# A change to a kernel

A Trainium2 kernel in Tile. Each change is traced through the code before it is run; then its result is given, and at the end why.

## The kernel

This version passes the check below. Parts that the changes do not touch are left out, as marked.

~~~python
from contextlib import ExitStack
import concourse.bass as bass
import concourse.tile as tile
from concourse import mybir
from concourse._compat import with_exitstack
# ... lines 6 to 11 stand in the diff
P = 128
HEADS = 16
HD = 64
EMB = 128
INNER = HEADS * HD
NC = INNER // P
DH = 341
FCH = [(0, 128), (128, 128), (256, 85)]
W = 32
NW = P // W
EPS = 1e-5
NEG = -1e30
LAG_PV = 2
LAG_T = 3
NVEC = 9
@with_exitstack
def body(ctx: ExitStack, tc: tile.TileContext, a, out: bass.AP):
    nc = tc.nc
    x = a["x"]
    B, S, _ = x.shape
    L = a["wqkv"].shape[0]
# ... lines 33 to 39 stand in the diff
    vp = stage1.enter_context(tc.tile_pool(name="vp", bufs=8))
    atp = stage1.enter_context(tc.tile_pool(name="atp", bufs=9))
    psum = stage1.enter_context(tc.tile_pool(name="psum", bufs=2, space=bass.MemoryType.PSUM))
    def pst(tag, bufs=2):
        return psum.tile([P, 512], F32, tag=tag, name=f"ps_{tag}", bufs=bufs)
    def tmpt(n=S):
        return tmp.tile([P, n], F32, tag="tmp", name="tmp_t")
    mm = nc.tensor.matmul
    ident = const.tile([P, P], F32, tag="ident", name="ident")
    make_identity(nc, ident)
    avg = const.tile([P, P], F32, tag="avg", name="avg")
    nc.vector.memset(avg, 1.0 / EMB)
    hsel = const.tile([P, 2], F32, tag="hsel", name="hsel")
    nc.vector.memset(hsel, 0.0)
    nc.vector.memset(hsel[0:HD, 0:1], 1.0)
    nc.vector.memset(hsel[HD:P, 1:2], 1.0)
    tabs = const.tile([P, NT, 4, HD], F32, tag="tabs", name="tabs")
    band = const.tile([P, 2, 2 * W], BF16, tag="band", name="band")
    ident16 = const.tile([P, P], BF16, tag="ident16", name="ident16")
    vecs = const.tile([P, L, NVEC], F32, tag="vecs", name="vecs")
# ... lines 60 to 73 stand in the diff
        xc = tmpt()
        nc.vector.tensor_tensor(xc, inT, mean[:, :S], ALU.subtract)
        sq = tmpt()
        nc.scalar.activation(sq, xc, AF.Square)
        var = pst("proj")
        for t in range(NT):
            mm(var[:, t : t + 1], lhsT=sq[:, t * P : (t + 1) * P], rhs=avg[:, 0:1], start=True, stop=True)
        rs = small.tile([P, NT], F32, tag="rs", name="rs")
        nc.vector.tensor_scalar(rs, var[:, 0:NT], EPS, None, ALU.add)
        nc.scalar.activation(rs, rs, AF.Sqrt)
        nc.vector.reciprocal(rs, rs)
        bc = pst("proj")
        for t in range(NT):
            nc.tensor.transpose(bc[:, t * P : (t + 1) * P], rs[:, t : t + 1].to_broadcast([P, P]), ident)
        nc.vector.tensor_tensor(outT, xc, bc[:, :S], ALU.mult)
        if g is not None:
            nc.vector.tensor_scalar(outT, outT, g, b, ALU.mult, ALU.add)
    def v_tile(xT_cols, wv, rows):
        vt = vp.tile([P, HEADS, HD + 1], F32, tag="v", name="v_t")
        nc.gpsimd.memset(vt[0:rows, :, HD : HD + 1], 1.0)
        for j in range(2):
            pv = pst("proj")
            mm(pv[0:rows, :], lhsT=xT_cols, rhs=wv[:, j * 512 : (j + 1) * 512], start=True, stop=True)
            dst = vt[0:rows, j * 8 : (j + 1) * 8, 0:HD]
            src = pv[0:rows, :].rearrange("p (h d) -> p h d", d=HD)
            if j == 0:
                nc.scalar.copy(dst, src)
            else:
                nc.vector.tensor_copy(dst, src)
        return vt
    def normalise(o):
        ov = o[:, 0 : 2 * (HD + 1)].rearrange("p (h d) -> p h d", d=HD + 1)
        rden = small.tile([P, 2, 1], F32, tag="rden", name="rden")
        nc.vector.reciprocal(rden, ov[:, :, HD : HD + 1])
        on = small.tile([P, 2, HD], F32, tag="on", name="on")
        nc.vector.tensor_tensor(on, ov[:, :, 0:HD], rden.to_broadcast([P, 2, HD]), ALU.mult)
        return on
    def attention(softmax, pv, side, first=()):
        items = [(c, t) for c in range(NC) for t in range(NT)]
        n = len(items)
        probs, ons, attnT = {}, {}, []
        at = None
        done = 0
        for k in range(n + LAG_T):
            if k < n:
                probs[k] = softmax(*items[k])
            if k < len(first):
                first[k]()
            while done < len(side) and done * n < (k + 1) * len(side):
                side[done]()
                done += 1
            if 0 <= k - LAG_PV < n:
                ons[k - LAG_PV] = normalise(pv(*items[k - LAG_PV], probs.pop(k - LAG_PV)))
            if k >= LAG_T:
                c, t = items[k - LAG_T]
                if t == 0:
                    at = pst("at", 1)
                nc.tensor.transpose(
                    at[:, t * P : (t + 1) * P], ons.pop(k - LAG_T).rearrange("p h d -> p (h d)"), ident
                )
                if t == NT - 1:
                    ac = atp.tile([P, S], F32, tag="attnT", name="attnT")
                    nc.vector.tensor_copy(ac, at[:, :S])
                    attnT.append(ac)
        return attnT
    def project_out(attnT, wo_):
        y = pst("proj")
        for c in range(NC):
            mm(y[:, :S], lhsT=wo_[:, c, :], rhs=attnT[c], start=(c == 0), stop=(c == NC - 1))
        return y
    with tc.tile_pool(name="s1", bufs=1) as s1, tc.tile_pool(name="s1r", bufs=3) as s1r:
        wq = s1.tile([P, INNER], F32, tag="wq", name="wq")
        wk = s1.tile([P, INNER], F32, tag="wk", name="wk")
        wv = s1.tile([P, INNER], F32, tag="wv", name="wv")
        wr = s1.tile([P, NC, EMB], F32, tag="wr", name="wr")
        emask = s1.tile([P, NT, S], F32, tag="emask", name="emask")
        xr = [s1.tile([P, NT, EMB], F32, tag=f"xr{b}", name=f"xr{b}") for b in range(B)]
        for b in range(B):
            nc.sync.dma_start(out=xr[b], in_=x[b].rearrange("(t p) e -> p t e", p=P))
        for t_, n_ in ((wv, "wv"), (wq, "wq"), (wk, "wk")):
            nc.scalar.dma_start(out=t_, in_=a[n_])
        nc.sync.dma_start(out=emask, in_=a["emask"])
        nc.sync.dma_start(out=wr, in_=a["wr"].rearrange("(c p) e -> p c e", p=P))
        nc.sync.dma_start(out=vecs, in_=a["vecs"])
        nc.sync.dma_start(out=band, in_=a["band"])
        nc.sync.dma_start(out=ident16, in_=a["ident16"])
        nc.sync.dma_start(out=tabs, in_=a["tabs"])
        x0T, xnT = [], []
        for b in range(B):
            xp = pst("pt")
            for t in range(NT):
                nc.tensor.transpose(xp[:, t * P : (t + 1) * P], xr[b][:, t, :], ident)
            xt = s1.tile([P, S], F32, tag=f"x0T{b}", name=f"x0T{b}")
            nc.scalar.copy(xt, xp[:, :S])
            x0T.append(xt)
        for b in range(B):
            xn = s1.tile([P, S], F32, tag=f"xnT{b}", name=f"xnT{b}")
            layernorm(x0T[b], xn)
            xnT.append(xn)
        def s1_v(b):
            return [v_tile(xnT[b][:, t * P : (t + 1) * P], wv, P) for t in range(NT)]
        def s1_qk(b, c):
            cols = slice(c * P, (c + 1) * P)
            qp = pst("proj")
            mm(qp[:, :S], lhsT=wq[:, cols], rhs=xnT[b], start=True, stop=True)
            qT = s1r.tile([P, S], F32, tag="qT", name="qT")
            nc.scalar.activation(qT, qp[:, :S], AF.Copy, scale=0.125)
            kp = pst("proj")
            mm(kp[:, :S], lhsT=wk[:, cols], rhs=xnT[b], start=True, stop=True)
            kT = s1r.tile([P, S], F32, tag="kT", name="kT")
            nc.scalar.copy(kT, kp[:, :S])
            return qT, kT
        ready = {0: (s1_v(0), {0: s1_qk(0, 0)})}
        for b in range(B):
            vts, qk = ready.pop(b)
            def softmax(c, t, qk=qk):
                qT, kT = qk[c]
                pr = s1r.tile([P, 2, S], F32, tag="pr", name="pr")
                nm = small.tile([P, 2], F32, tag="nm", name="nm")
                for h in range(2):
                    rows = slice(h * HD, (h + 1) * HD)
                    sc = pst("sc")
                    mm(sc[:, :S], lhsT=qT[rows, t * P : (t + 1) * P], rhs=kT[rows, :], start=True, stop=True)
                    nc.vector.tensor_reduce(nm[:, h : h + 1], sc[:, :S], AX.X, ALU.max, negate=True)
                    nc.scalar.activation(pr[:, h, :], sc[:, :S], AF.Exp, bias=nm[:, h : h + 1])
                return pr
            def pv(c, t, pr, vts=vts):
                o = pst("o", 1)
                pts = []
                for h in range(2):
                    pt = pst("pt")
                    for kt in range(NT):
                        nc.tensor.transpose(pt[:, kt * P : (kt + 1) * P], pr[:, h, kt * P : (kt + 1) * P], ident)
                    ptm = s1r.tile([P, S], F32, tag="ptm", name="ptm")
                    nc.vector.tensor_tensor(ptm, pt[:, :S], emask[:, t, :], ALU.mult)
                    pts.append(ptm)
                for h in range(2):
                    for kt in range(NT):
                        mm(
                            o[:, h * (HD + 1) : (h + 1) * (HD + 1)],
                            lhsT=pts[h][:, kt * P : (kt + 1) * P],
                            rhs=vts[kt][:, 2 * c + h, :],
                            start=(kt == 0),
                            stop=(kt == NT - 1),
                        )
                return o
            def step_qk(b_, c_, into):
                into[c_] = s1_qk(b_, c_)
            nothing = lambda: None
            side = []
            for c in range(1, NC):
                side += [lambda c=c, b=b, qk=qk: step_qk(b, c, qk)] + [nothing] * (NT - 1)
            if b + 1 < B:
                nxt = {}
                def step_next(b=b, nxt=nxt):
                    ready[b + 1] = (s1_v(b + 1), nxt)
                    step_qk(b + 1, 0, nxt)
                side += [step_next]
            side += [nothing] * (NC * NT - len(side))
            attnT = attention(softmax, pv, side)
# ... lines 234 to 287 stand in the diff
            scales.unsqueeze(1).to_broadcast([P, NT, 4 * HD]),
# ... lines 289 to 384 stand in the diff
                    )
# ... lines 386 to 461 stand in the diff
            g = tmpt()
            nc.scalar.activation(g[0:fn, :], gp[0:fn, 0, :], AF.Gelu, bias=vecs[0:fn, i, 6 + f : 7 + f])
            u = tmpt()
# ... lines 465 to 488 stand in the diff
        op = one_t()
        for t in range(NT):
            nc.tensor.transpose(op[:, t * P : (t + 1) * P], fin[:, t * P : (t + 1) * P], ident)
        ot = tmpt()
        nc.scalar.copy(ot, op[:, :S])
        nc.sync.dma_start(
            out=out[b].rearrange("(t p) e -> p t e", p=P),
            in_=ot.rearrange("p (t e) -> p t e", e=EMB),
        )
def _constants(n):
    import ml_dtypes
    import numpy as np
    f = np.float32
    half = np.arange(0, HD, 2, dtype=f)
    inv_freq = (f(1.0) / np.power(f(10000.0), half / f(HD))).astype(f)
    t = np.arange(n, dtype=f)
    freqs = (t[:, None] * inv_freq[None, :]).astype(f)
    base = ((half + f(0.4 * HD)) / f(1.4 * HD)).astype(f)
    power = (t - f(n // 2)) / f(W // 2)
    scale = np.power(base[None, :], power[:, None]).astype(f)
    cos, sin = np.cos(freqs), np.sin(freqs)
    inv = (f(1.0) / scale).astype(f)
    nt = n // P
    def by_token(lo, hi):
        return np.concatenate([lo, hi], 1).astype(f).reshape(nt, P, HD).transpose(1, 0, 2)
    tabs = np.stack(
        [
            by_token(cos * scale, cos * scale) * f(8.0),
            by_token(-sin * scale, sin * scale) * f(8.0),
            by_token(cos * inv, cos * inv),
            by_token(-sin * inv, sin * inv),
        ],
        axis=2,
    )
    q = np.arange(W)[:, None]
    k = np.arange(2 * W)[None, :] - W
    seen = (q >= k) & (q <= k + W)
    other = np.tile(np.where(seen, 0.0, NEG), (P // W, 1))
    first = other.copy()
    first[0:W] = np.where(seen & (k >= 0), 0.0, NEG)
    band = np.stack([first, other], 1).astype(ml_dtypes.bfloat16)
    key = np.arange(P)[:, None, None, None] + P * np.arange(nt)[None, None, :, None]
    qry = P * np.arange(nt)[None, :, None, None] + np.arange(P)[None, None, None, :]
    emask = np.where(key > qry, np.exp(-50.0), 1.0).astype(f).reshape(P, nt, n)
    ident16 = np.eye(P).astype(ml_dtypes.bfloat16)
    return {"tabs": tabs, "band": band, "emask": emask, "ident16": ident16}
def kernel(**inputs):
    import numpy as np
    import concourse.bacc as bacc
    from concourse.bass_utils import run_bass_kernel_spmd
    g = {k: np.asarray(v) for k, v in inputs.items()}
    x = g["L0_attn_x"]
    n_layers = g["L0_ffn_Wqkv"].shape[0]
    vecs = np.zeros((P, n_layers, NVEC), np.float32)
    for j, name in ((0, "L0_ffn_ln_g"), (1, "L0_ffn_ln_b"), (2, "L0_ffn_b2")):
        vecs[:, :, j] = g[name].T
    for half in range(2):
        for c, (f0, fn) in enumerate(FCH):
            vecs[:fn, :, 3 + 3 * half + c] = g["L0_ffn_b1"][:, half * DH + f0 : half * DH + f0 + fn].T
    qs, ks = g["L0_ffn_q_scale"], g["L0_ffn_k_scale"]
    swap = lambda s: np.roll(s, -(HD // 2), axis=1)
    scales = np.concatenate([qs, swap(qs), ks, swap(ks)], 1)
    arrays = {
        "x": x,
        "wq": g["L0_attn_Wq"],
        "wk": g["L0_attn_Wk"],
        "wv": g["L0_attn_Wv"],
        "wr": g["L0_attn_Wr"],
        "wqkv": g["L0_ffn_Wqkv"],
        "wo": g["L0_ffn_Wo"],
        "w1": g["L0_ffn_W1"],
        "w2": g["L0_ffn_W2"],
        "vecs": vecs,
        "scales": scales,
        **_constants(x.shape[1]),
    }
    arrays = {k: np.ascontiguousarray(v) for k, v in arrays.items()}
    nc = bacc.Bacc("TRN2", target_bir_lowering=False, num_devices=1)
    aps = {
        k: nc.dram_tensor(f"in_{k}_dram", v.shape, mybir.dt.from_np(v.dtype), kind="ExternalInput").ap()
# ... lines 569 to 575 left out
~~~

## The check

Each version is built for the chip and then run in the instruction-level simulator with its race detector on. The run must end, and the outputs must be finite and agree with the reference within bounds. A version can fail by a data race, a semaphore race, a deadlock, NaN or inf, wrong values, a read of memory that it has not written, or a refusal by the build. The simulator fills memory that was never written with NaN and refuses most reads of bytes that still belong to an earlier tile. Tile gives a tile its slot at its first write; tiles of one tag take their slots in the order in which the code first writes them, while other ready work may be reordered; a deadlock over slots is found when the kernel is built.

## Change 1, to the kernel above

~~~diff
--- before.py
+++ after.py
@@ -6,6 +6,7 @@
 from concourse.masks import make_identity
 F32 = mybir.dt.float32
 BF16 = mybir.dt.bfloat16
+I32 = mybir.dt.int32
 AF = mybir.ActivationFunctionType
 ALU = mybir.AluOpType
 AX = mybir.AxisListType
@@ -33,7 +34,7 @@
     NT = S // P
     const = ctx.enter_context(tc.tile_pool(name="const", bufs=1))
     res = ctx.enter_context(tc.tile_pool(name="res", bufs=1))
-    wts = ctx.enter_context(tc.tile_pool(name="wts", bufs=2))
+    wts = ctx.enter_context(tc.tile_pool(name="wts", bufs=1))
     tmp = ctx.enter_context(tc.tile_pool(name="tmp", bufs=7))
     small = ctx.enter_context(tc.tile_pool(name="small", bufs=4))
     stage1 = ExitStack()
@@ -60,14 +61,6 @@
     x1T = [res.tile([P, S], F32, tag=f"x1T{b}", name=f"x1T{b}") for b in range(B)]
     def new_xT():
         return res.tile([P, S], F32, tag="xT", name="xT", bufs=B + 1)
-    def load_attn_weights(i):
-        w = wts.tile([P, 3 * INNER], F32, tag="wqkv", name=f"wqkv{i}")
-        for j in range(3):
-            nc.sync.dma_start(
-                out=w[:, j * INNER : (j + 1) * INNER],
-                in_=a["wqkv"][i, :, j * INNER : (j + 1) * INNER],
-            )
-        return w
     def layernorm(inT, outT, g=None, b=None):
         mean = pst("proj")
         mm(mean[:, :S], lhsT=avg, rhs=inT, start=True, stop=True)
@@ -234,54 +227,52 @@
             y = project_out(attnT, wr)
             nc.vector.tensor_tensor(x1T[b], y[:, :S], x0T[b], ALU.add)
     stage1.close()
-    s2 = ctx.enter_context(tc.tile_pool(name="s2", bufs=2))
-    wts2 = ctx.enter_context(tc.tile_pool(name="wts2", bufs=2))
+    s2 = ctx.enter_context(tc.tile_pool(name="s2", bufs=1))
     ps = ctx.enter_context(tc.tile_pool(name="ps2", bufs=1, space=bass.MemoryType.PSUM))
-    def load_other_weights(i):
-        o = wts2.tile([P, NC, EMB], F32, tag="wo", name=f"wo{i}")
+    def load_part(i, j):
+        w = wts.tile([P, INNER], F32, tag=f"w{j}", name=f"w{j}_{i}")
+        nc.sync.dma_start(out=w, in_=a["wqkv"][i, :, j * INNER : (j + 1) * INNER])
+        return w
+    def load_wo(i):
+        o = wts.tile([P, NC, EMB], F32, tag="wo", name=f"wo{i}")
         nc.sync.dma_start(out=o, in_=a["wo"][i].rearrange("(c p) e -> p c e", p=P))
-        w1 = wts2.tile([P, 2 * DH], F32, tag="w1", name=f"w1_{i}")
+        return o
+    def load_ffn(i):
+        w1 = wts.tile([P, 2 * DH], F32, tag="w1", name=f"w1_{i}")
         nc.sync.dma_start(out=w1, in_=a["w1"][i])
-        w2 = wts2.tile([P, len(FCH), EMB], F32, tag="w2", name=f"w2_{i}")
+        w2 = wts.tile([P, len(FCH), EMB], F32, tag="w2", name=f"w2_{i}")
         for f, (f0, fn) in enumerate(FCH):
             nc.sync.dma_start(out=w2[0:fn, f, :], in_=a["w2"][i, f0 : f0 + fn, :])
-        return o, w1, w2
-    def wide(tag, bufs):
-        return ps.tile([P, 2, 512], F32, tag=tag, name=f"ps_{tag}", bufs=bufs)
+        return w1, w2
     def proj_t():
-        return wide("proj", 2)
+        return ps.tile([P, 2, 512], F32, tag="proj", name="ps_proj", bufs=2)
     def att_t():
-        return wide("att", 1)
+        return ps.tile([P, 2, 512], F32, tag="att", name="ps_att", bufs=1)
     def one_t():
         return ps.tile([P, 512], F32, tag="one", name="ps_one", bufs=2)
-    def layernorm_2(inT, outT, g=None, b=None):
-        mean = one_t()
-        mm(mean[:, :S], lhsT=avg, rhs=inT, start=True, stop=True)
-        xc = tmpt()
-        nc.vector.tensor_tensor(xc, inT, mean[:, :S], ALU.subtract)
-        sq = tmpt()
-        nc.scalar.activation(sq, xc, AF.Square)
-        var = one_t()
-        for t in range(NT):
-            mm(var[:, t : t + 1], lhsT=sq[:, t * P : (t + 1) * P], rhs=avg[:, 0:1], start=True, stop=True)
-        rs = small.tile([P, NT], F32, tag="rs", name="rs")
-        nc.vector.tensor_scalar(rs, var[:, 0:NT], EPS, None, ALU.add)
-        nc.scalar.activation(rs, rs, AF.Sqrt)
-        nc.vector.reciprocal(rs, rs)
-        bc = one_t()
-        for t in range(NT):
-            nc.tensor.transpose(bc[:, t * P : (t + 1) * P], rs[:, t : t + 1].to_broadcast([P, P]), ident)
-        nc.vector.tensor_tensor(outT, xc, bc[:, :S], ALU.mult)
-        if g is not None:
-            nc.vector.tensor_scalar(outT, outT, g, b, ALU.mult, ALU.add)
+    def heads(ap):
+        return ap.rearrange("p (h d) -> p h d", d=HD)
+    def flat(pt):
+        return pt.rearrange("p a n -> p (a n)")
+    def rsqrt(v, n):
+        y = small.tile([P, n], F32, tag=f"y{n}", name="y")
+        t = small.tile([P, n], F32, tag=f"yt{n}", name="yt")
+        ti = t.bitcast(I32)
+        nc.vector.tensor_scalar(ti, v.bitcast(I32), 1, None, ALU.logical_shift_right)
+        nc.vector.tensor_scalar(y.bitcast(I32), ti, -1.0, 1597463007.0, ALU.mult, ALU.add)
+        for k in range(3):
+            nc.gpsimd.tensor_tensor(t, y, y, ALU.mult)
+            nc.gpsimd.tensor_tensor(t, t, v, ALU.mult)
+            nc.gpsimd.tensor_scalar(t, t, -0.5, 1.5, ALU.mult, ALU.add)
+            nc.gpsimd.tensor_tensor(y if k < 2 else v, y, t, ALU.mult)
     def shift_into(dst, src):
         nc.gpsimd.memset(dst[HD:P, 0:1], 0.0)
         nc.gpsimd.tensor_copy(dst[0:HD, :], src[0:HD, :])
         nc.gpsimd.tensor_copy(dst[HD:P, 1:S], src[HD:P, 0 : S - 1])
     def layer_tables(i):
-        scales = wts2.tile([P, 4 * HD], F32, tag="scales", name="scales")
+        scales = s2.tile([P, 4 * HD], F32, tag="scales", name="scales")
         nc.sync.dma_start(out=scales, in_=a["scales"][i : i + 1].to_broadcast([P, 4 * HD]))
-        lt = s2.tile([P, NT, 4, HD], F32, tag="lt", name="lt")
+        lt = s2.tile([P, NT, 4, HD], F32, tag="lt", name="lt", bufs=2)
         nc.gpsimd.tensor_tensor(
             lt.rearrange("p t f d -> p t (f d)"),
             tabs.rearrange("p t f d -> p t (f d)"),
@@ -289,96 +280,145 @@
             ALU.mult,
         )
         return lt
-    def heads(ap):
-        return ap.rearrange("p (h d) -> p h d", d=HD)
-    def flat(pt):
-        return pt.rearrange("p a n -> p (a n)")
-    def rotated(i, b, T, xs, w, lt, ss):
-        out = []
-        for j in range(2):
-            p = proj_t()
-            for a in range(2):
-                c0 = j * INNER + a * 512
-                mm(p[:, a, :], lhsT=xs[:, T * P : (T + 1) * P], rhs=w[:, c0 : c0 + 512], start=True, stop=True)
-            pf = flat(p)
-            sq = s2.tile([P, INNER], F32, tag="t1", name="sq", bufs=3)
-            nc.scalar.activation(sq, pf, AF.Square)
-            nc.vector.tensor_reduce(ss[:, j * HEADS : (j + 1) * HEADS], heads(sq), AX.X, ALU.add)
-            t0 = s2.tile([P, INNER], F32, tag="rot", name="rot", bufs=5)
-            nc.vector.tensor_tensor(
-                heads(t0), heads(pf), lt[:, T, 2 * j].unsqueeze(1).to_broadcast([P, HEADS, HD]), ALU.mult
+    class Unit:
+        def __init__(self, i, b, T):
+            self.i, self.b, self.T = i, b, T
+            self.r = [None, None]
+    def layernorm_steps(state, inT, g=None, b=None):
+        def mean():
+            m = one_t()
+            mm(m, lhsT=avg, rhs=inT(), start=True, stop=True)
+            xc = state["xc"] = tmpt()
+            nc.vector.tensor_tensor(xc, inT(), m, ALU.subtract)
+            sq = state["sq"] = tmpt()
+            nc.scalar.activation(sq, xc, AF.Square)
+        def var():
+            v = one_t()
+            for t in range(NT):
+                mm(v[:, t : t + 1], lhsT=state["sq"][:, t * P : (t + 1) * P], rhs=avg[:, 0:1], start=True, stop=True)
+            rs = state["rs"] = small.tile([P, NT], F32, tag="rs", name="rs")
+            nc.vector.tensor_scalar(rs, v[:, 0:NT], EPS, None, ALU.add)
+            rsqrt(rs, NT)
+        def scale():
+            bc = one_t()
+            for t in range(NT):
+                nc.tensor.transpose(
+                    bc[:, t * P : (t + 1) * P], state["rs"][:, t : t + 1].to_broadcast([P, P]), ident
+                )
+            h = state["h"] = s2.tile([P, S], F32, tag="hT", name="hT", bufs=2)
+            nc.vector.tensor_tensor(h, state["xc"], bc, ALU.mult)
+            if g is not None:
+                nc.vector.tensor_scalar(h, h, g, b, ALU.mult, ALU.add)
+        return mean, var, scale
+    def project(u, j):
+        p = proj_t()
+        for c in range(2):
+            mm(
+                p[:, c, :],
+                lhsT=u.xs[:, u.T * P : (u.T + 1) * P],
+                rhs=wpart[j][:, c * 512 : (c + 1) * 512],
+                start=True,
+                stop=True,
             )
-            t1 = s2.tile([P, INNER], F32, tag="t1", name="t1", bufs=3)
-            half = HD // 2
-            nc.vector.tensor_tensor(
-                t1.rearrange("p (h t d) -> p h t d", t=2, d=half),
-                pf.rearrange("p (h t d) -> p h t d", t=2, d=half)[:, :, ::-1, :],
-                lt[:, T, 2 * j + 1]
-                .rearrange("p (t d) -> p t d", t=2)
-                .unsqueeze(1)
-                .to_broadcast([P, HEADS, 2, half]),
-                ALU.mult,
-            )
-            nc.gpsimd.tensor_tensor(t0, t0, t1, ALU.add)
-            out.append(t0)
-        return out
-    def windows_of_v(T, xs, w, vw, vw_next):
-        p = proj_t()
-        for a in range(2):
-            c0 = 2 * INNER + a * 512
-            mm(p[:, a, :], lhsT=xs[:, T * P : (T + 1) * P], rhs=w[:, c0 : c0 + 512], start=True, stop=True)
-        vt = s2.tile([P, 2, NC, HD + 1], F32, tag="vt", name="vt")
+        return flat(p)
+    def square(u, j):
+        u.sq = s2.tile([P, INNER], F32, tag="t1", name="sq", bufs=3)
+        nc.scalar.activation(u.sq, u.p[j], AF.Square)
+    def sum_squares(u, j):
+        if j == 0:
+            u.ss = small.tile([P, 2 * HEADS], F32, tag="ss", name="ss")
+        nc.vector.tensor_reduce(u.ss[:, j * HEADS : (j + 1) * HEADS], heads(u.sq), AX.X, ALU.add)
+    def rotate(u, j):
+        t0 = u.r[j] = s2.tile([P, INNER], F32, tag="rot", name="rot", bufs=6)
+        lt, pf, half = u.lt, u.p[j], HD // 2
+        nc.vector.tensor_tensor(
+            heads(t0), heads(pf), lt[:, u.T, 2 * j].unsqueeze(1).to_broadcast([P, HEADS, HD]), ALU.mult
+        )
+        t1 = u.t1 = s2.tile([P, INNER], F32, tag="t1", name="t1", bufs=3)
+        nc.vector.tensor_tensor(
+            t1.rearrange("p (h t d) -> p h t d", t=2, d=half),
+            pf.rearrange("p (h t d) -> p h t d", t=2, d=half)[:, :, ::-1, :],
+            lt[:, u.T, 2 * j + 1]
+            .rearrange("p (t d) -> p t d", t=2)
+            .unsqueeze(1)
+            .to_broadcast([P, HEADS, 2, half]),
+            ALU.mult,
+        )
+    def add_rotated(u, j):
+        nc.gpsimd.tensor_tensor(u.r[j], u.r[j], u.t1, ALU.add)
+    def inverse_norms(u):
+        nc.vector.tensor_scalar(u.ss, u.ss, 1e-24, None, ALU.max)
+        rsqrt(u.ss, 2 * HEADS)
+    def over_norm(u, j):
+        nc.gpsimd.tensor_tensor(
+            heads(u.r[j]),
+            heads(u.r[j]),
+            u.ss[:, j * HEADS : (j + 1) * HEADS].unsqueeze(2).to_broadcast([P, HEADS, HD]),
+            ALU.mult,
+        )
+    def new_kT():
+        return s2.tile([P, NC, W + P], F32, tag="kT", name="kT", bufs=2)
+    def new_vw():
+        return s2.tile([P, NW, NC, HD + 1], F32, tag="vw", name="vw", bufs=4)
+    def v_windows(u, nxt):
+        vt = s2.tile([P, 2, NC, HD + 1], F32, tag="vt", name="vt", bufs=2)
         nc.gpsimd.memset(vt[:, :, :, HD : HD + 1], 1.0)
-        src = flat(p).rearrange("p (c a d) -> p a c d", a=2, d=HD)
-        for a in range(2):
-            nc.scalar.copy(vt[:, a, :, 0:HD], src[:, a])
+        src = u.p[2].rearrange("p (c a d) -> p a c d", a=2, d=HD)
+        for c in range(2):
+            nc.scalar.copy(vt[:, c, :, 0:HD], src[:, c])
+        if u.T == 0:
+            u.vw = new_vw()
+            for c in range(2):
+                nc.gpsimd.memset(u.vw[c * HD : c * HD + W, 0], 0.0)
+        if nxt is not None:
+            nxt.vw = new_vw()
         for j in range(NW):
             rows = slice(j * W, (j + 1) * W)
-            for a in range(2):
-                nc.sync.dma_start(out=vw[a * HD + W : (a + 1) * HD, j], in_=vt[rows, a])
-                to = vw[a * HD : a * HD + W, j + 1] if j + 1 < NW else None
-                if to is None and vw_next is not None:
-                    to = vw_next[a * HD : a * HD + W, 0]
-                if to is not None:
-                    nc.sync.dma_start(out=to, in_=vt[rows, a])
-    def transposed(r, dst, col0):
+            for c in range(2):
+                nc.sync.dma_start(out=u.vw[c * HD + W : (c + 1) * HD, j], in_=vt[rows, c])
+                if j + 1 < NW:
+                    nc.sync.dma_start(out=u.vw[c * HD : c * HD + W, j + 1], in_=vt[rows, c])
+                elif nxt is not None:
+                    nc.sync.dma_start(out=nxt.vw[c * HD : c * HD + W, 0], in_=vt[rows, c])
+    def transposed(src, g, dst, col0):
+        tp = one_t()
+        for c in range(4):
+            nc.tensor.transpose(
+                tp[:, c * P : (c + 1) * P], src[:, (4 * g + c) * P : (4 * g + c + 1) * P], ident
+            )
+        nc.scalar.copy(dst[:, 4 * g : 4 * g + 4, col0 : col0 + P], tp.rearrange("p (c t) -> p c t", c=4))
+    def transpose_q(u):
+        u.qT = s2.tile([P, NC, P], F32, tag="qT", name="qT", bufs=1)
         for g in range(2):
-            tp = one_t()
-            for c in range(4):
-                nc.tensor.transpose(
-                    tp[:, c * P : (c + 1) * P], r[:, (4 * g + c) * P : (4 * g + c + 1) * P], ident
-                )
-            nc.scalar.copy(dst[:, 4 * g : 4 * g + 4, col0 : col0 + P], tp.rearrange("p (c t) -> p c t", c=4))
-    def attend(T, qr, kr, rn, kT, kT_next, vw, wo_, xt, xn):
-        for j, r in ((0, qr), (1, kr)):
-            nc.gpsimd.tensor_tensor(
-                heads(r),
-                heads(r),
-                rn[:, j * HEADS : (j + 1) * HEADS].unsqueeze(2).to_broadcast([P, HEADS, HD]),
-                ALU.mult,
-            )
-        qT = s2.tile([P, NC, P], F32, tag="T", name="qT", bufs=5)
-        transposed(qr, qT, 0)
-        transposed(kr, kT, W)
-        if kT_next is not None:
-            nc.gpsimd.tensor_copy(kT_next[:, :, 0:W], kT[:, :, P : P + W])
+            transposed(u.r[0], g, u.qT, 0)
+    def transpose_k(u):
+        if u.T == 0:
+            u.kT = new_kT()
+            nc.gpsimd.memset(u.kT[:, :, 0:W], 0.0)
+        for g in range(2):
+            transposed(u.r[1], g, u.kT, W)
+    def carry_k(u, nxt):
+        if nxt is not None:
+            nxt.kT = new_kT()
+            nc.gpsimd.tensor_copy(nxt.kT[:, :, 0:W], u.kT[:, :, P : P + W])
+    def scores(u):
         sc = att_t()
-        for a in range(2):
+        for c in range(2):
             mm(
-                sc[:, a, :],
+                sc[:, c, :],
                 lhsT=ident16,
-                rhs=band[:, min(T, 1)].unsqueeze(1).to_broadcast([P, NC, 2 * W]),
+                rhs=band[:, min(u.T, 1)].unsqueeze(1).to_broadcast([P, NC, 2 * W]),
                 start=True,
                 stop=False,
                 skip_group_check=True,
             )
         for c in range(NC):
             for j in range(NW):
-                for a in range(2):
+                for h in range(2):
                     mm(
-                        sc[j * W : (j + 1) * W, a, c * 2 * W : (c + 1) * 2 * W],
-                        lhsT=qT[a * HD : (a + 1) * HD, c, j * W : (j + 1) * W],
-                        rhs=kT[a * HD : (a + 1) * HD, c, j * W : (j + 2) * W],
+                        sc[j * W : (j + 1) * W, h, c * 2 * W : (c + 1) * 2 * W],
+                        lhsT=u.qT[h * HD : (h + 1) * HD, c, j * W : (j + 1) * W],
+                        rhs=u.kT[h * HD : (h + 1) * HD, c, j * W : (j + 2) * W],
                         start=False,
                         stop=True,
                         skip_group_check=True,
@@ -386,76 +426,69 @@
         s3 = sc.rearrange("p a (c n) -> p a c n", n=2 * W)
         mx = small.tile([P, 2, NC], F32, tag="mx", name="mx")
         nc.vector.tensor_reduce(mx, s3, AX.X, ALU.max)
-        pr = s2.tile([P, NC, 2, 2 * W], F32, tag="pr", name="pr")
-        nc.vector.tensor_tensor(pr.rearrange("p c a n -> p a c n"), s3, mx.unsqueeze(3).to_broadcast([P, 2, NC, 2 * W]), ALU.subtract)
-        prf = pr.rearrange("p c a n -> p (c a n)")
-        nc.scalar.activation(prf, prf, AF.Exp)
-        pT = s2.tile([P, NC, P], F32, tag="T", name="pT", bufs=5)
-        on = s2.tile([P, NC, 2, HD], F32, tag="on", name="on", bufs=1)
+        u.pr = s2.tile([P, NC, 2, 2 * W], F32, tag="pr", name="pr", bufs=2)
+        nc.vector.tensor_tensor(
+            u.pr.rearrange("p c a n -> p a c n"), s3, mx.unsqueeze(3).to_broadcast([P, 2, NC, 2 * W]), ALU.subtract
+        )
+    def exponents(u):
+        u.prf = u.pr.rearrange("p c a n -> p (c a n)")
+        nc.scalar.activation(u.prf, u.prf, AF.Exp)
+    def transpose_p(u):
+        u.pT = s2.tile([P, NC, P], F32, tag="pT", name="pT", bufs=2)
         for g in range(2):
-            tp = one_t()
-            for c in range(4):
-                nc.tensor.transpose(tp[:, c * P : (c + 1) * P], prf[:, (4 * g + c) * P : (4 * g + c + 1) * P], ident)
-            nc.scalar.copy(pT[:, 4 * g : 4 * g + 4].rearrange("p c t -> p (c t)"), tp)
+            transposed(u.prf, g, u.pT, 0)
+    def times_v(u, g):
+        if g == 0:
+            u.on = s2.tile([P, NC, 2, HD], F32, tag="on", name="on", bufs=1)
+        o = att_t()
+        for c in range(4):
+            for j in range(NW):
+                for h in range(2):
+                    mm(
+                        o[j * W : (j + 1) * W, h, c * (HD + 1) : (c + 1) * (HD + 1)],
+                        lhsT=u.pT[h * HD : (h + 1) * HD, 4 * g + c, j * W : (j + 1) * W],
+                        rhs=u.vw[h * HD : (h + 1) * HD, j, 4 * g + c, :],
+                        start=True,
+                        stop=True,
+                    )
+        ov = o[:, :, 0 : 4 * (HD + 1)].rearrange("p a (c d) -> p a c d", d=HD + 1)
+        rden = small.tile([P, 2, 4, 1], F32, tag="rden", name="rden")
+        nc.vector.reciprocal(rden, ov[:, :, :, HD : HD + 1])
+        nc.vector.tensor_tensor(
+            u.on[:, 4 * g : 4 * g + 4].rearrange("p c a d -> p a c d"),
+            ov[:, :, :, 0:HD],
+            rden.to_broadcast([P, 2, 4, HD]),
+            ALU.mult,
+        )
+    def transpose_o(u):
+        u.aT = s2.tile([P, NC, P], F32, tag="aT", name="aT", bufs=2)
         for g in range(2):
-            o = att_t()
-            for c in range(4):
-                for j in range(NW):
-                    for a in range(2):
-                        mm(
-                            o[j * W : (j + 1) * W, a, c * (HD + 1) : (c + 1) * (HD + 1)],
-                            lhsT=pT[a * HD : (a + 1) * HD, 4 * g + c, j * W : (j + 1) * W],
-                            rhs=vw[a * HD : (a + 1) * HD, j, 4 * g + c, :],
-                            start=True,
-                            stop=True,
-                        )
-            ov = o[:, :, 0 : 4 * (HD + 1)].rearrange("p a (c d) -> p a c d", d=HD + 1)
-            rden = small.tile([P, 2, 4, 1], F32, tag="rden", name="rden")
-            nc.vector.reciprocal(rden, ov[:, :, :, HD : HD + 1])
-            nc.vector.tensor_tensor(
-                on[:, 4 * g : 4 * g + 4].rearrange("p c a d -> p a c d"),
-                ov[:, :, :, 0:HD],
-                rden.to_broadcast([P, 2, 4, HD]),
-                ALU.mult,
+            transposed(u.on.rearrange("p c a d -> p (c a d)"), g, u.aT, 0)
+    def project_out_2(u):
+        y = u.y = one_t()
+        for c in range(NC):
+            mm(y[:, 0:P], lhsT=wo_w[0][:, c, :], rhs=u.aT[:, c, :], start=(c == 0), stop=(c == NC - 1))
+    def residual(u):
+        if u.T == 0:
+            u.xn = new_xT()
+        else:
+            u.xn = units[u.n - 1].xn
+        cols = slice(u.T * P, (u.T + 1) * P)
+        nc.vector.tensor_tensor(u.xn[:, cols], u.y[:, 0:P], xT[u.b][:, cols], ALU.add)
+        if u.T + 1 == NT:
+            xT[u.b] = u.xn
+    class Ffn:
+        def __init__(self, i, b):
+            self.i, self.b, self.us, self.st = i, b, [], {}
+            self.mean, self.var, self.scale = layernorm_steps(
+                self.st, lambda: self.xs, vecs[:, i, 0:1], vecs[:, i, 1:2]
             )
-        aT = s2.tile([P, NC, P], F32, tag="T", name="aT", bufs=5)
-        transposed(on.rearrange("p c a d -> p (c a d)"), aT, 0)
-        y = one_t()
-        for c in range(NC):
-            mm(y[:, 0:P], lhsT=wo_[:, c, :], rhs=aT[:, c, :], start=(c == 0), stop=(c == NC - 1))
-        cols = slice(T * P, (T + 1) * P)
-        nc.vector.tensor_tensor(xn[:, cols], y[:, 0:P], xt[:, cols], ALU.add)
-    def new_kT():
-        return s2.tile([P, NC, W + P], F32, tag="kT", name="kT", bufs=2)
-    def new_vw():
-        return s2.tile([P, NW, NC, HD + 1], F32, tag="vw", name="vw", bufs=3)
-    def attention_layer(i, b, w, wo_, lt):
-        xs = s2.tile([P, S], F32, tag="xs", name="xs")
-        shift_into(xs, xT[b])
-        xn = new_xT()
-        kT, vw = new_kT(), new_vw()
-        nc.gpsimd.memset(kT[:, :, 0:W], 0.0)
-        for a in range(2):
-            nc.gpsimd.memset(vw[a * HD : a * HD + W, 0], 0.0)
-        for T in range(NT):
-            last = T + 1 == NT
-            kT_next, vw_next = (None, None) if last else (new_kT(), new_vw())
-            ss = small.tile([P, 2 * HEADS], F32, tag="ss", name="ss")
-            q, k = rotated(i, b, T, xs, w, lt, ss)
-            windows_of_v(T, xs, w, vw, vw_next)
-            nc.vector.tensor_scalar(ss, ss, 1e-24, None, ALU.max)
-            nc.scalar.activation(ss, ss, AF.Sqrt)
-            nc.vector.reciprocal(ss, ss)
-            attend(T, q, k, ss, kT, kT_next, vw, wo_, xT[b], xn)
-            kT, vw = kT_next, vw_next
-        xT[b] = xn
-    def ffn_layer(i, b, w1, w2):
-        xs = tmpt()
-        shift_into(xs, xT[b])
-        h = s2.tile([P, S], F32, tag="hT", name="hT")
-        layernorm_2(xs, h, vecs[:, i, 0:1], vecs[:, i, 1:2])
-        us = []
-        for f, (f0, fn) in enumerate(FCH):
+        def shift(self):
+            self.xs = tmpt()
+            shift_into(self.xs, xT[self.b])
+        def chunk(self, f):
+            i, (f0, fn), h = self.i, FCH[f], self.st["h"]
+            w1 = ffn_w[0][0]
             gp = proj_t()
             mm(gp[0:fn, 0, :], lhsT=w1[:, DH + f0 : DH + f0 + fn], rhs=h, start=True, stop=True)
             mm(gp[0:fn, 1, :], lhsT=w1[:, f0 : f0 + fn], rhs=h, start=True, stop=True)
@@ -465,24 +498,126 @@
             nc.vector.scalar_tensor_tensor(
                 u[0:fn, :], gp[0:fn, 1, :], vecs[0:fn, i, 3 + f : 4 + f], g[0:fn, :], ALU.add, ALU.mult
             )
-            us.append(u)
-        y = one_t()
-        for f, (f0, fn) in enumerate(FCH):
-            mm(y, lhsT=w2[0:fn, f, :], rhs=us[f][0:fn, :], start=(f == 0), stop=(f == len(FCH) - 1))
-        xn = new_xT()
-        nc.vector.scalar_tensor_tensor(xn, y, vecs[:, i, 2:3], xT[b], ALU.add, ALU.add)
-        xT[b] = xn
-    xT = []
+            self.us.append(u)
+        def out(self):
+            w2 = ffn_w[0][1]
+            y = one_t()
+            for f, (f0, fn) in enumerate(FCH):
+                mm(y, lhsT=w2[0:fn, f, :], rhs=self.us[f][0:fn, :], start=(f == 0), stop=(f == len(FCH) - 1))
+            xn = new_xT()
+            nc.vector.scalar_tensor_tensor(xn, y, vecs[:, self.i, 2:3], xT[self.b], ALU.add, ALU.add)
+            xT[self.b] = xn
+            if self.b + 1 == B and self.i + 1 < L:
+                ffn_w[0] = load_ffn(self.i + 1)
+    units = [Unit(i, b, T) for i in range(L) for b in range(B) for T in range(NT)]
+    for n, u in enumerate(units):
+        u.n = n
+    wpart = [load_part(0, j) for j in range(3)]
+    wo_w = [load_wo(0)]
+    ffn_w = [load_ffn(0)]
+    xT = [None] * B
+    def unit(n):
+        return units[n] if 0 <= n < len(units) else None
+    def follower(u):
+        return units[u.n + 1] if u.T + 1 < NT else None
+    def begin(u):
+        if u is None:
+            return
+        if u.T == 0:
+            u.xs = s2.tile([P, S], F32, tag="xs", name="xs", bufs=2)
+            shift_into(u.xs, xT[u.b])
+            if u.b == 0:
+                u.lt = layer_tables(u.i)
+            else:
+                u.lt = units[u.n - 1].lt
+        else:
+            u.xs, u.lt = units[u.n - 1].xs, units[u.n - 1].lt
+        u.p = [None] * 3
+    def do_project(u, j):
+        u.p[j] = project(u, j)
+        if u.b + 1 == B and u.T + 1 == NT and u.i + 1 < L:
+            wpart[j] = load_part(u.i + 1, j)
+    def slot(n, ffn):
+        u, prev, nxt, new = unit(n), unit(n - 1), unit(n + 1), unit(n + 2)
+        if u:
+            scores(u)
+        if new:
+            do_project(new, 0)
+            square(new, 0)
+        if u:
+            exponents(u)
+        if prev:
+            project_out_2(prev)
+            if prev.b + 1 == B and prev.T + 1 == NT and prev.i + 1 < L:
+                wo_w[0] = load_wo(prev.i + 1)
+        if new:
+            sum_squares(new, 0)
+        if prev:
+            residual(prev)
+        if ffn and n % NT == 0:
+            ffn.shift()
+        if new:
+            rotate(new, 0)
+            do_project(new, 2)
+            v_windows(new, follower(new))
+        if u:
+            transpose_p(u)
+        if new:
+            add_rotated(new, 0)
+            do_project(new, 1)
+            square(new, 1)
+        if u:
+            times_v(u, 0)
+        if new:
+            sum_squares(new, 1)
+        if nxt:
+            transpose_q(nxt)
+        if u:
+            times_v(u, 1)
+        if ffn and n % NT == 1:
+            ffn.var()
+        if ffn and n % NT == 2:
+            ffn.chunk(0)
+        if new:
+            inverse_norms(new)
+            over_norm(new, 0)
+        if nxt:
+            transpose_k(nxt)
+        if new:
+            rotate(new, 1)
+            add_rotated(new, 1)
+            over_norm(new, 1)
+        if nxt:
+            carry_k(nxt, follower(nxt))
+        if ffn:
+            if n % NT == 0:
+                ffn.mean()
+            if n % NT == 1:
+                ffn.scale()
+            if n % NT == 2:
+                ffn.chunk(1)
+                ffn.chunk(2)
+            if n % NT == 3:
+                ffn.out()
+        begin(unit(n + 3))
+        if u:
+            transpose_o(u)
     for b in range(B):
+        st = {}
+        steps = layernorm_steps(st, lambda b=b: x1T[b])
+        for s_ in steps:
+            s_()
         t_ = new_xT()
-        layernorm_2(x1T[b], t_)
-        xT.append(t_)
-    for i in range(L):
-        w, (wo_, w1, w2) = load_attn_weights(i), load_other_weights(i)
-        lt = layer_tables(i)
-        for b in range(B):
-            attention_layer(i, b, w, wo_, lt)
-            ffn_layer(i, b, w1, w2)
+        nc.vector.tensor_copy(t_, st["h"])
+        xT[b] = t_
+    with tc.manual_schedule():
+        begin(units[0])
+        ffn = None
+        for n in range(-2, len(units) + NT):
+            if n >= NT and n % NT == 0:
+                prev = units[n - 1]
+                ffn = Ffn(prev.i, prev.b)
+            slot(n, ffn)
     for b in range(B):
         fin = tmpt()
         nc.vector.tensor_tensor(fin, x1T[b], xT[b], ALU.add)
~~~

### Trace

1. The diff in order.
 - `I32` is added; pool `wts` goes from 2 to 1 buffers, and `load_attn_weights` goes.
 - `wts2` goes; `load_part`, `load_wo` and `load_ffn` write tags `w0`..`w2`, `wo`, `w1`, `w2` in `wts`.
 - `layernorm_2` becomes `layernorm_steps`; `rsqrt` replaces Sqrt and reciprocal; `scales` and `lt` move to `s2`.
 - `rotated`, `windows_of_v` and `attend` are split into small steps on `Unit` objects; tags `T` and `rot` are resized; `vw` gets 4 slots.
 - `residual` and `Ffn.out` both take tiles from `new_xT`.
 - `slot(n, ffn)` interleaves the units `prev`, `u`, `nxt` and `new` and one FFN under `tc.manual_schedule()`.
 - `new_xT`, a context line, keeps `bufs=B + 1`.

2. Shapes. `mm(m, lhsT=avg, rhs=inT(), ...)` fills a 512-column tile and `n % NT == 3` calls `ffn.out()`, so S = 512 and NT = 4. B and L are read from the inputs and have no printed value. The `for b` and `for i` loops and the `i + 1 < L` reloads make several sequences the intended case.

3. PSUM. `proj` is 2 slots × 2 banks, `att` 1 × 2, `one` 2 × 1, eight in all, which the Trainium skill gives per partition. Can `proj` run out? In one slot p[0] is read last by `rotate(new, 0)`, p[2] by `v_windows`, and p[1] by `rotate(new, 1)`. The p[1] projection follows p[0]'s last reader. `chunk(0)` comes after p[2] is consumed, and `chunk(1)`, `chunk(2)` after `rotate(new, 1)`. Two slots suffice. For `att`, the scores tile is read by the max and subtract before `times_v(u, 0)`. The `y` from `one_t` is consumed by `residual` with only `sum_squares` between.

4. Is the new arithmetic legal? `rsqrt` shifts an int32 view right by 1, then computes -1·ti + 1597463007 on VectorE in fp32. The rounding only blurs a seed, which three Newton rounds refine. The GpSimd operations touch `t`, `y`, `v` and SBUF tiles only, never PSUM. The last trip writes `v`, reading `y` and `t`. `t` is written through its own bitcast before any read. No fault.

5. `s2` slots, middle slot m.
 - `vw`: `v_windows(new)` for m+2 allocates m+3's while `times_v(u)` still needs m's; live are m, m+1, m+2, m+3, four of four.
 - `kT`: `carry_k` allocates for m+2 after `scores(u)` has read m's; live are m+1 and m+2, two of two.
 - `qT`: one slot, rewritten for m+1 after `scores(u)`.
 - `t1`: three slots, one sq and one t1 alive at a time.
 - `rot`: r[0] and r[1] of a unit die in the next slot's transposes; six suffice.
 - `xs`, `lt`: two each, and the tile two sequences back has its last projection before `begin` needs it.
 These close.

6. Weights with one slot. `do_project` reloads part j only after the last unit of the layer has projected with it. `load_wo` follows the last `project_out_2`, and `load_ffn` sits in the last `out`. Old readers precede each new load, so none blocks. Space shrinks in `wts`; growth elsewhere is about `vw` 8 KiB, with a total far under the limit.

7. `xT` slots: who holds B + 1 slots, and when? Before the loop, `new_xT` gives A0..A(B-1), one per b.
 - n = 1: `residual(units[0])` has T == 0 and writes X0, so B + 1 are live.
 - n = 4: `residual(units[3])` is the last reader of A0, then `xT[0] = X0`. A0 is freed and B are live. `Ffn` for sequence 0 is made, and `shift` reads X0.
 - n = 5: `residual(units[4])`, T == 0, writes X1 for sequence 1 into A0's slot. Live are X0, X1, and A1..A(B-1): B + 1, all of them.
 - n = 6: `residual(units[5])` reads A1.
 - n = 7: `residual(units[6])` reads A1, then `ffn.out()` for sequence 0 calls `new_xT`, and its `scalar_tensor_tensor(xn, y, ..., xT[self.b], ...)` writes a tile F0.

8. Which slot can F0 take? X0 is an input of the very instruction that writes F0, so it is not released. X1 still gets its last columns at n = 8. A1 is read again at n = 8 by `residual(units[7])` through `xT[u.b][:, cols]`. A2 and later are needed by later sequences. No slot is free; the code needs B + 2 there.

9. Could another order help? `residual(units[7])` does not depend on F0, so a free scheduler could issue it first and release A1. But the loop is inside `tc.manual_schedule()`, whose name states the written order. Both writers are VectorE instructions, and that queue is strict FIFO by the Trainium skill, so F0 waits for A1's release and that release waits behind F0. The old code kept one sequence at a time: X0 was finished, and A0 free, before F0; B + 1 was enough there. The body of `manual_schedule` is not printed.

10. Does another B escape? With B = 1 and L > 1, at n = 7 the live tiles are X0 and X1, both slots; `residual(units[7])` still needs X0, so it also sticks. Only B = L = 1 has no second sequence.

11. Values: `begin(unit(n + 3))` with T == 0 runs at n = 4(k-1)+1 and reads `xT[u.b]`. The FFN of sequence k-2 finishes at n = 4(k-1)+3. With B = 2, sequence k needs exactly that output and would get the pre-FFN tile. With B ≥ 3 the needed output is from k-3 and is ready. B is not printed, and this would be met after the slot cycle in any case.

12. Remaining places. `tmp` with 7 slots: xs, xc and sq die by `scale`; then three g and three u follow, of which g dies at once. `hT` has two slots. `small` tags have four and short lives. Nothing stops there.

13. Weighing: the `xT` ring is one slot short at n = 7 on the written order, so the build should find a cycle over slots. Stale values for B = 2 rank second, being reached only if the schedule could be completed. The forecast is a deadlock; the doubt is whether `manual_schedule` allows some reordering.

Verdict before the run: it deadlocks (chance of passing: 8 in 100).

### Result

The version deadlocked.

~~~text
DeadlockException: Deadlock detected!
Tile w1_0_5645 (needed by I-5646, InstDMACopy from kernel.py::242) is waiting for a slot of tag 'w1' of pool 'wts' (bufs=1); all of that tag's slots are held by w1_0_5639.
Tile w2_0_5647 (needed by I-5648, InstDMACopy from kernel.py::245) is waiting for a slot of tag 'w2' of pool 'wts' (bufs=1); all of that tag's slots are held by w2_0_5641.
If the tiles on a line above must be live at the same time, raise bufs= for their tag or give some of them another tag.
  line 707, in kernel: with tile.TileContext(nc) as tc:
~~~

## Trying a fix

The message shows two tiles named `w1_0` claiming tag `w1` of `wts` (`w2_0` likewise). `load_part(0, j)` builds tag and name from `f"w{j}"`, so QKV parts 1 and 2 get `w1` and `w2`, the literal FFN tags of `load_ffn(0)`. The change put both in `wts` with `bufs=1`. `load_ffn(0)` wants the slots before the loop that reads the parts, so 5639 and 5641 are held while 5645 and 5647 wait. Trace step 6 counted them as separate. The parts need tags of their own; a second buffer would only leave unlike weights mixed in one ring. Trace steps 7 and 8 find a separate shortage behind it: `ffn.out()` writes F0 with B + 1 `xT` tiles still live, so `new_xT` needs B + 2.

~~~diff
--- before.py
+++ after.py
@@ -61,5 +61,5 @@
     x1T = [res.tile([P, S], F32, tag=f"x1T{b}", name=f"x1T{b}") for b in range(B)]
     def new_xT():
-        return res.tile([P, S], F32, tag="xT", name="xT", bufs=B + 1)
+        return res.tile([P, S], F32, tag="xT", name="xT", bufs=B + 2)
     def layernorm(inT, outT, g=None, b=None):
         mean = pst("proj")
@@ -231,5 +231,5 @@
     ps = ctx.enter_context(tc.tile_pool(name="ps2", bufs=1, space=bass.MemoryType.PSUM))
     def load_part(i, j):
-        w = wts.tile([P, INNER], F32, tag=f"w{j}", name=f"w{j}_{i}")
+        w = wts.tile([P, INNER], F32, tag=f"wqkv{j}", name=f"wqkv{j}_{i}")
         nc.sync.dma_start(out=w, in_=a["wqkv"][i, :, j * INNER : (j + 1) * INNER])
         return w
~~~

Tags `wqkv0` to `wqkv2` no longer meet `w1` and `w2`, so each first load has a free slot and each reload follows its last readers. The extra `xT` slot lets F0 be written while A1 awaits its last residual. The cost is about 4.2 KiB in `wts` and 2 KiB in `res` per partition; at B = 4 the total is near 200 KiB of about 208. Stale reads at B below 3 remain the main doubt. Chance of passing: 77 in 100.

The patched version passed the check.

The run confirms that the two hunks together pass the check; the patched version was not run on a chip. The patch cures the fault and gives up only space, about 4.2 KiB in `wts` and 2 KiB in `res` per partition. Renaming the tags in `load_ffn` would have served as well. On the printed order of the loads, `bufs=2` on tags `w1` and `w2` should also let both kinds be live, so tags of their own were not the only cure; that was not run. No run tested either hunk alone, so the need for `bufs=B + 2` is not proven.

## Why change 1 failed

In Tile, tiles of one tag in one pool share its slots, whatever function writes them and whatever they hold. With `bufs=1`, two kinds of tile that must be live together cannot share a tag. Before the change the QKV weights had tag `wqkv` in `wts`, while `w1` and `w2` stood in `wts2`; both the pool and the tag kept them apart.

On a chip. The build stops while the instructions are being ordered, so no program exists and nothing reaches a chip.

The trace in hindsight. The outcome was forecast right by another cause: steps 7 to 9 decided it on the `xT` ring, while the message names `w1` and `w2`.

Step 6 is false: "Old readers precede each new load, so none blocks". The initial `load_ffn(0)` precedes every projection reading `wpart[1]` and `wpart[2]`. Step 1 listed both tag sets without comparing them. Step 1 is also wrong on two tags: `lt` was already in `s2`, so only `scales` moves there, and tag `T` is not resized but split into `qT`, `pT` and `aT`.

Step 10 is false: "`residual(units[7])` still needs X0". With B = 1, `out` at n = 7 has set `xT[0]` to F0. X0 is F0's own input and X1 is still being filled, so the shortage itself stands.

Step 3's "only `sum_squares` between" omits the conditional `load_wo`.

Step 9 guessed from the name `manual_schedule`. Step 6's space remark was not summed, and it leaves out `rot`, which goes from 5 to 6 slots of 4 KiB per partition. Its "far under the limit" does not hold at B = 4: the fix's total of near 200 KiB, less the 6.2 KiB that the fix adds, leaves about 194 of about 208. The `xT` shortage alone was not run; the patched version has `bufs=B + 2`. Step 11's "from k-3" holds for B = 3 alone; in general the needed output is from k-B, which is ready for every B of 3 or more. Step 11's B stays open, though the pass shows that the stale read it feared did not fail the check on these inputs.

To carry over. When pools are merged or tags are built with an f-string, expand every tag of the pool and compare: no more tiles of one tag can be live at once than its `bufs`, whatever their kinds.
